# A change to a kernel

A Trainium2 kernel in raw Bass. Each change is traced through the code before it is run; then its result is given, and at the end why.

## The inputs

The reference program's inputs, by name, type and shape:

~~~text
x: float32 [512, 512]
src: int32 [8192]
dst: int32 [8192]
edge_attr_8: float32 [8192, 8]
L0_gnn_Wq: float32 [512, 512]
L0_gnn_bq: float32 [512]
L0_gnn_Wk: float32 [512, 512]
L0_gnn_bk: float32 [512]
L0_gnn_Wv: float32 [512, 512]
L0_gnn_bv: float32 [512]
L0_gnn_Wo: float32 [512, 512]
L0_gnn_bo: float32 [512]
L0_gnn_ln1_g: float32 [512]
L0_gnn_ln1_b: float32 [512]
L0_gnn_ln2_g: float32 [512]
L0_gnn_ln2_b: float32 [512]
L0_gnn_W1: float32 [512, 1024]
L0_gnn_b1: float32 [1024]
L0_gnn_W2: float32 [1024, 512]
L0_gnn_b2: float32 [512]
L1_gnn_W_l: float32 [512, 512]
L1_gnn_b_l: float32 [512]
L1_gnn_W_r: float32 [512, 512]
L1_gnn_gamma: float32 [512]
L1_gnn_beta: float32 [512]
L2_gnn_W1: float32 [512, 1024]
L2_gnn_b1: float32 [1024]
L2_gnn_W2: float32 [1024, 512]
L2_gnn_b2: float32 [512]
L3_gnn_eps: float32 []
L3_gnn_W1: float32 [512, 512]
L3_gnn_b1: float32 [512]
L3_gnn_W2: float32 [512, 512]
L3_gnn_b2: float32 [512]
L3_gnn_gamma: float32 [512]
L3_gnn_beta: float32 [512]
~~~

## The kernel

This version passes the check below. Parts that the changes do not touch are left out, as marked.

~~~python
from contextlib import ExitStack
import concourse.bass as bass
from concourse import mybir
ALU = mybir.AluOpType
ACT = mybir.ActivationFunctionType
AX = mybir.AxisListType
F32 = mybir.dt.float32
BF16 = mybir.dt.bfloat16
F16 = mybir.dt.float16
I32 = mybir.dt.int32
U32 = mybir.dt.uint32
P = 128
N = 512
D = 512
F = 1024
H = 8
DH = D // H
E = 8192
NT = N // P
FT = F // P
ET = E // P
BS = 16
NB = N // BS
BT = 3
GT = NB * BT
CAP = BT * P
REC_SLOTS = GT * P
FAR = float(1 << 20)
REC = 2 + H
LN_EPS = 1e-5
NO_EDGE = -1e30
M_FLOOR = -1e25
W_SHIFT = 60.0
TINY = 1e-37
COLS = {}
# ... lines 36 to 38 left out
N_COLS = sum(t for _, t in COLS.values())
ROWS = ("bv", "bo", "b2_0", "b2_2", "b2_3", "gamma3", "beta3")
def gnn_kernel(nc, x, src, dst, bias, eps, cols, rows, wq, wk, wv, wo, w1_0, w2_0,
               wl_t, wr_t, w1_2, w2_2, w1_3t, w2_3t, out):
    ctx = ExitStack()
    with ctx:
        def sb(name, shape, dt=F32):
            return ctx.enter_context(nc.sbuf_tensor(name, shape, dt))
        def sem(name):
            return ctx.enter_context(nc.semaphore(name))
        def k_major(w):
            return w.rearrange("(k p) n -> p k n", p=P)
# ... lines 51 to 61 left out
        row_bc = sb("row_bc", [P, len(ROWS), D])
# ... lines 63 to 66 left out
        src_i = sb("src_i", [P, ET], I32)
        src_f = sb("src_f", [P, ET])
        dst_f = sb("dst_f", [P, ET])
        blk_f = sb("blk_f", [P, ET])
        bmax = sb("bmax", [P, H])
        bmax_all = sb("bmax_all", [P, H])
        wpart = sb("wpart", [P, GT, 3, H], BF16)
        iota_n = sb("iota_n", [P, N], F16)
        iota_b = sb("iota_b", [P, NB])
        ident = sb("ident", [P, P])
        ident_b = sb("ident_b", [P, P], BF16)
        before = sb("before", [P, P])
        ones = sb("ones", [P, P])
        row_i = sb("row_i", [P, ET], I32)
        rank_f = sb("rank_f", [P, ET])
        near_i = sb("near_i", [P, ET], I32)
        near_f = sb("near_f", [P, ET])
        slot_lo = sb("slot_lo", [P, ET], I32)
        slot_hi = sb("slot_hi", [P, ET], I32)
        earlier = sb("earlier", [P, NB])
        top = sb("top", [P, 1])
# ... lines 88 to 99 left out
        rsum = sb("rsum", [P, NT, 4])
        dinv_c = sb("dinv_c", [P, NT])
        flat = big[:, :, :].rearrange("p a n -> p (a n)")
        onehot = flat[:, 0:NB * ET]
        prefix = flat[:, NB * ET:2 * NB * ET]
        keep = flat[:, 2 * NB * ET:3 * NB * ET]
        spare = flat[:, 3 * NB * ET:]
        att_b = spare[:, 0:ET * H].rearrange("p (t h) -> p t h", h=H)
        iota_i = spare[:, ET * H:ET * H + N].bitcast(I32)
        late = row_bc[:, 1:, :].rearrange("p a n -> p (a n)")
        rec = late[:, 0:ET * REC].rearrange("p (t r) -> p t r", r=REC)
        empty = late[:, ET * REC:ET * REC + GT * REC // 4]
        c2 = wslot[:, 0, :, :]
        stage = wslot[:, 1, :, :].rearrange("p t n -> p (t n)")[:, 0:2 * NT * BS * (H + 1)].rearrange(
            "p (s c) -> p s c", s=2)
        wrest = z_sb[:, :, :].rearrange("p t n -> p (t n)")[:, 0:GT * H].rearrange("p (g h) -> p g h", h=H)
        wpart_f = wpart[:, :, :, :].rearrange("p g k h -> p (g k h)").bitcast(F32)
        rcnt_bc = wpart_f[:, 0:N]
        dinv_bc = wpart_f[:, N:2 * N]
        srec = z_sb[:, :, :].rearrange("p t n -> p (t n)")[:, GT * H:GT * (H + REC)].rearrange(
            "p (g r) -> p g r", r=REC)
        wide_b = wide[:, :, :].rearrange("p a n -> p (a n)").bitcast(BF16)
        w_ring = wide_b[:, 0:2 * BT * 3 * P].rearrange("p (s k c) -> p s k c", s=2 * BT, k=3)
        i_ring = wide_b[:, 2 * BT * 3 * P:2 * BT * (3 * P + BS)].rearrange("p (s c) -> p s c", s=2 * BT)
        d_ring = wide_b[:, 2 * BT * (3 * P + BS):2 * BT * (3 * P + BS + N)].rearrange("p (s n) -> p s n", s=2 * BT)
        no_edge = wide_b[:, 0:NT * N].rearrange("p (t n) -> p t n", t=NT)
        peak = wide[:, 2:6, :]
        diag = wide[:, 6:8, :].rearrange("p s (t c) -> p s t c", t=NT)
        score = [t_sb, wslot[:, 1, :, :], wslot[:, 2, :, :]]
        w1_0s = big[:, 0:8, :].rearrange("p (k a) n -> p k (a n)", a=2)
        w2_0s = big[:, 8:16, :]
        wl_s, wr_s = big[:, 16:20, :], big[:, 20:24, :]
        w1_3s, w2_3s = big[:, 24:28, :], big[:, 28:32, :]
        w1_2s = wslot[:, 0:2, :, :].rearrange("p s (k a) n -> p (s k) (a n)", a=2)
        w2_2s = wslot[:, 2:4, :, :].rearrange("p s k n -> p (s k) n")
        c1_loop, c2_loop = q_t, k_t
        def colp(name, t):
            a, _ = COLS[name]
            return col[:, a + t:a + t + 1]
        def rowp(name):
            return row_bc[:, ROWS.index(name), :]
        bank = [ctx.enter_context(nc.psum_tensor(f"bank{i}", [P, 512], F32)) for i in range(8)]
        sorted_d = nc.dram_tensor("sorted_records", [GT * P, REC], F32)
        S = {name: sem(name) for name in (
# ... lines 144 to 146 left out
            "vector_order", "scalar_order", "pool_order",
            "consts", "eps_column", "bias_col", "empties", "ln_var", "ln_std", "ln_coef", "h_ready", "z_ready",
            "edge_sums", "edge_bases", "bias_top", "bias_top_all", "bias_low", "rec_ready", "weights_exp",
            "rows_made", "tiles_made",
            "turned", "t_ready", "q_mm", "q_ready", "k_mm", "k_ready", "v_mm", "v_ready",
            "c1_ready", "no_edge_ready", "bv_in", "earlier_ready", "index_steps", "split_steps", "round_built", "table_ready", "scatter_open", "b_out", "row_moved",
            "peak_steps", "peaks", "peak_mm", "diag_steps", "diag_ready", "floor_mm", "lowered", "wd_ready", "wd_used", "b_mm", "b_ready",
            "st_mm", "score_ready", "e_ready", "p_ready", "pv_mm", "att_ready", "bigfree", "wslotfree",
            "wo_mm", "x1h_ready", "ff1_mm", "ff1_ready", "ff2_mm",
# ... lines 156 to 161 left out
        def _(sp):
# ... lines 163 to 166 left out
            sp.dma_start(row_bc[:, 0, :], rows[0:1, :].partition_broadcast(P)).then_inc(S["bv_in"], 16)
            sp.wait_ge(S["empties"], 1)
            def clear():
                sp.dma_start(sorted_d[:, :].rearrange("(p s g) r -> p s (g r)", p=P, s=4),
                             empty.unsqueeze(1).broadcast_to([P, 4, GT * REC // 4])).then_inc(S["cleared"], 16)
            clear()
            sp.wait_ge(S["cleared"], 16)
            sp.sem_inc(S["table_ready"], 1)
            sp.dma_start(wslot[:, 3, :, :], k_major(wo)).then_inc(S["wo_in"], 16)
            sp.wait_ge(S["turned"], NT)
            sp.wait_ge(S["earlier_ready"], 1)
            rounds = sp.value_load(rounds_i[0:1, 0:1], min_val=1, max_val=E // CAP + 1)
            with nc.sync.Fori(0, rounds) as r:
                sp.wait_ge(S["round_built"], r + 1)
                sp.wait_ge(S["scattered"], 16 * ET * r + 16 * ET)
                sp.dma_start(srec.rearrange("p g r -> p (g r)"),
                             sorted_d[:, :].rearrange("(p g) r -> p (g r)", p=P)).then_inc(S["srec_in"], 16)
                sp.wait_ge(S["srec_in"], 16 * r + 16)
                clear()
                sp.wait_ge(S["cleared"], 16 * r + 32)
                sp.sem_inc(S["table_ready"], 1)
            for n in range(1, len(ROWS)):
                sp.dma_start(row_bc[:, n, :], rows[n:n + 1, :].partition_broadcast(P)
                             ).then_inc(S["rows_in"], 16)
            sp.wait_ge(S["pv_mm"], H)
            sp.dma_start(w1_0s, k_major(w1_0)).then_inc(S["w1_0_in"], 16)
            sp.dma_start(w2_0s, k_major(w2_0)).then_inc(S["w2_0_in"], 16)
            sp.dma_start(wl_s, k_major(wl_t)).then_inc(S["wl_in"], 16)
            sp.dma_start(wr_s, k_major(wr_t)).then_inc(S["wr_in"], 16)
            sp.dma_start(w1_3s, k_major(w1_3t)).then_inc(S["w1_3_in"], 16)
            sp.dma_start(w2_3s, k_major(w2_3t)).then_inc(S["w2_3_in"], 16)
            sp.wait_ge(S["c2_ready"], NT)
            sp.dma_start(w1_2s, k_major(w1_2)).then_inc(S["w1_2_in"], 16)
            sp.wait_ge(S["wo_mm"], NT)
# ... lines 201 to 206 left out
        def _(pool):
            nc.gpsimd.memset(empty, -1.0).then_inc(S["empties"], 1)
            nc.gpsimd.iota(iota_i[:, :], [[1, N]], base=0, channel_multiplier=0).then_inc(S["pool_order"], 1)
            nc.gpsimd.memset(ident[:, :], 0.0).then_inc(S["pool_order"], 1)
# ... lines 211 to 216 left out
            pool.wait_ge(S["bias_top"], 1)
            nc.gpsimd.partition_all_reduce(bmax_all[:, :], bmax[:, :], P,
                                           bass.bass_isa.ReduceOp.max).then_inc(S["bias_top_all"], 1)
            pool.wait_ge(S["rec_ready"], 2)
            pool.wait_ge(S["weights_exp"], 1)
            pool.wait_ge(S["earlier_ready"], 1)
            rounds = pool.value_load(rounds_i[0:1, 0:1], min_val=1, max_val=E // CAP + 1)
            last_row = pool.to_reg(REC_SLOTS - 1)
            with nc.gpsimd.Fori(0, rounds) as r:
                pool.wait_ge(S["table_ready"], r + 1)
                pool.wait_ge(S["rows_made"], r + 1)
                pool.sem_inc(S["scatter_open"], 1)
                for t in range(ET):
                    nc.gpsimd.indirect_dma_start(
                        out=sorted_d[:, :], out_offset=bass.IndirectOffsetOnAxis(ap=row_i[:, t:t + 1], axis=0),
                        in_=rec[:, t, :], in_offset=None, bounds_check=last_row, oob_is_err=False
                    ).then_inc(S["scattered"], 16)
                with nc.gpsimd.Fori(0, NB // 2) as i:
                    for u in range(2):
                        pool.wait_ge(S["b_out"], r * NB + i * 2 + (u + 3))
                        part = stage[:, u, :]
                        at = bass.ds(i * (2 * BS) + u * BS, BS)
                        nc.gpsimd.tensor_tensor(c2[:, :, at], c2[:, :, at],
                                                part[:, NT * P:].rearrange("p (t i) -> p t i", i=BS), ALU.add)
                        nc.gpsimd.tensor_tensor(big[:, :, at], big[:, :, at],
                                                part[:, 0:NT * P].rearrange("p (a i) -> p a i", i=BS), ALU.add
                                                ).then_inc(S["b_ready"], 1)
            pool.wait_ge(S["b_ready"], rounds * NB + 2)
            for h in range(H):
                for t in range(NT):
                    pool.wait_ge(S["e_ready"], h * NT + t + 1)
                    p = big[:, t * H + h, :]
                    nc.gpsimd.tensor_tensor(p, score[h % 3][:, t, :], p, ALU.mult).then_inc(S["p_ready"], 1)
        @block.scalar
        def _(act):
            act.dma_start(idx_src[:, :], src.rearrange("(p t) -> p t", p=P)).then_inc(S["src_in"], 16)
            act.dma_start(idx_dst[:, :], dst.rearrange("(p t) -> p t", p=P)).then_inc(S["dst_in"], 16)
            act.dma_start(att_b[:, :, :], bias.rearrange("(p t) h -> p t h", p=P)).then_inc(S["bias_in"], 16)
            act.dma_start(col[:, :], cols).then_inc(S["cols_in"], 16)
            act.dma_start(gin_c[:, :], eps.rearrange("(a b) -> a b", a=1).partition_broadcast(P)
                          ).then_inc(S["eps_in"], 16)
            def ln_std(n):
                act.wait_ge(S["ln_var"], n)
                if n == 1:
                    act.wait_ge(S["eps_column"], 1)
                nc.scalar.activation(std[:, :], mv[:, :, 1], ACT.Sqrt, bias=eps_c[:, 0:1]).then_inc(S["ln_std"], 1)
            def ln_relu(n, m, source):
                act.wait_ge(S["ln_coef"], n)
                for t in range(NT):
                    nc.scalar.activation(h_sb[:, t, :], source[:, t, :], ACT.Relu, bias=shift[:, t:t + 1],
                                         scale=rstd[:, t:t + 1]).then_inc(S["h_ready"], 1)
            def to_t(done, banks, gain=None, offset=None):
                for t in range(NT):
                    act.wait_ge(S["turned"], done + t + 1)
                    kw = {}
                    if gain:
                        kw = dict(bias=colp(offset, t), scale=colp(gain, t))
                    nc.scalar.activation(t_sb[:, t, :], bank[banks + t][:, :], ACT.Identity, **kw
                                         ).then_inc(S["t_ready"], 1)
            ln_std(1)
            ln_relu(1, 1, x_sb)
            ln_std(2)
            act.wait_ge(S["bias_low"], 1)
            nc.scalar.activation(rec[:, :, 2:REC], att_b[:, :, :], ACT.Exp).then_inc(S["weights_exp"], 1)
            act.wait_ge(S["cols_in"], 16)
            nc.scalar.mul(bq8[:, :], col[:, COLS["bq"][0]:COLS["bq"][0] + NT], DH ** -0.5
                          ).then_inc(S["scalar_order"], 1)
            to_t(0, 0, "ln1_g", "ln1_b")
            act.wait_ge(S["scalar_order"], 1)
            for t in range(NT):
                act.wait_ge(S["q_mm"], t + 1)
                nc.scalar.activation(q_t[:, t, :], bank[4 + t][:, :], ACT.Identity, bias=bq8[:, t:t + 1],
                                     scale=DH ** -0.5).then_inc(S["q_ready"], 1)
            for t in range(NT):
                act.wait_ge(S["k_mm"], t + 1)
                nc.scalar.activation(k_t[:, t, :], bank[t][:, :], ACT.Identity, bias=colp("bk", t)
                                     ).then_inc(S["k_ready"], 1)
            act.wait_ge(S["earlier_ready"], 1)
            rounds = act.value_load(rounds_i[0:1, 0:1], min_val=1, max_val=E // CAP + 1)
            act.wait_ge(S["v_mm"], NT)
            act.sem_inc(S["b_out"], 2)
            with nc.scalar.Fori(0, rounds) as r:
                with nc.scalar.Fori(0, NB // 2) as i:
                    for u in range(2):
                        act.wait_ge(S["b_mm"], r * NB + i * 2 + (u + 1))
                        act.wait_ge(S["b_ready"], r * NB + i * 2 + (u + 1))
                        nc.scalar.copy(stage[:, u, NT * P:], bank[6 + u][:, 0:NT * BS])
                        nc.scalar.copy(stage[:, u, 0:NT * P], bank[4 + u][:, :]).then_inc(S["b_out"], 1)
            for t in range(NT):
                act.wait_ge(S["c2_turned"], t + 1)
                nc.scalar.copy(c1[:, t, :], bank[4 + t][:, :]).then_inc(S["c1_ready"], 1)
            def exps(h):
                for t in range(NT):
                    act.wait_ge(S["lowered"], h * NT + t + 1)
                    nc.scalar.activation(score[h % 3][:, t, :], score[h % 3][:, t, :], ACT.Exp
                                         ).then_inc(S["e_ready"], 1)
            for h in range(H):
                for t in range(NT):
# ... lines 315 to 317 left out
                    if h == 0:
                        act.wait_ge(S["b_ready"], rounds * NB + 2)
                    nc.scalar.copy(score[h % 3][:, t, :], bank[t][:, :]).then_inc(S["score_ready"], 1)
                if h >= 2:
# ... lines 322 to 368 left out
        def _(dve):
            order = [0]
            def link(ins):
                order[0] += 1
                ins.then_inc(S["vector_order"], 1)
                dve.wait_ge(S["vector_order"], order[0])
            def mark(ins):
                order[0] += 1
                ins.then_inc(S["vector_order"], 1)
            def settle():
                dve.wait_ge(S["vector_order"], order[0])
            def statistics(source, done):
                for t in range(NT):
                    mark(nc.vector.bn_stats(stats[:, t, :], source[:, t, :]))
                settle()
                for t in range(NT):
                    last = nc.vector.bn_aggr(mv[:, t, :], stats[:, t, :])
                    if t < NT - 1:
                        mark(last)
                last.then_inc(S[done], 1)
            def ln_coef(n):
                dve.wait_ge(S["ln_std"], n)
                link(nc.vector.reciprocal(rstd[:, :], std[:, :]))
                nc.vector.scalar_tensor_tensor(out=shift[:, :], in0=mv[:, :, 0], scalar=-1.0, in1=rstd[:, :],
                                               op0=ALU.mult, op1=ALU.mult).then_inc(S["ln_coef"], 1)
                dve.wait_ge(S["ln_coef"], n)
            def ln_plain(source):
                for t in range(NT):
                    nc.vector.tensor_scalar(z_sb[:, t, :], source[:, t, :], rstd[:, t:t + 1], shift[:, t:t + 1],
                                            ALU.mult, ALU.add).then_inc(S["z_ready"], 1)
            nc.vector.memset(eps_c[:, :], LN_EPS).then_inc(S["eps_column"], 1)
            mark(nc.vector.memset(v_sb[:, :, :, DH:DH + 1], 1.0))
            mark(nc.vector.memset(keep, 1.0))
            dve.wait_ge(S["pool_order"], 1)
            mark(nc.vector.tensor_copy(iota_n[:, :], iota_i[:, :]))
            mark(nc.vector.tensor_copy(iota_b[:, :], iota_i[:, 0:NB]))
            settle()
            mark(nc.vector.memset(keep.rearrange("p (b t) -> p b t", b=NB)[:, :, 0:1], 0.0))
            dve.wait_ge(S["src_in"], 16)
            mark(nc.vector.tensor_copy(src_f[:, :], idx_src[:, :]))
            link(nc.vector.tensor_single_scalar(src_i[:, :], idx_src[:, :], 4, ALU.logical_shift_right))
            link(nc.vector.tensor_copy(blk_f[:, :], src_i[:, :]))
            oh = onehot.rearrange("p (b t) -> p b t", b=NB)
            pf = prefix.rearrange("p (b t) -> p b t", b=NB)
            link(nc.vector.tensor_tensor(oh, blk_f[:, :].unsqueeze(1).broadcast_to([P, NB, ET]),
                                         iota_b[:, :].unsqueeze(2).broadcast_to([P, NB, ET]), ALU.is_equal))
            nc.vector.tensor_tensor_scan(prefix, keep, onehot, 0.0, ALU.mult, ALU.add).then_inc(S["edge_sums"], 1)
            dve.wait_ge(S["bias_in"], 16)
            nc.vector.tensor_reduce(bmax[:, :], att_b[:, :, :].rearrange("p t h -> p h t"), AX.X, ALU.max
                                    ).then_inc(S["bias_top"], 1)
            dve.wait_ge(S["empties"], 1)
            nc.vector.scalar_tensor_tensor(out=rec[:, :, 0], in0=blk_f[:, :], scalar=-float(BS), in1=src_f[:, :],
                                           op0=ALU.mult, op1=ALU.add).then_inc(S["rec_ready"], 1)
            dve.wait_ge(S["dst_in"], 16)
            link(nc.vector.tensor_copy(dst_f[:, :], idx_dst[:, :]))
            nc.vector.tensor_copy(rec[:, :, 1], dst_f[:, :]).then_inc(S["rec_ready"], 1)
            dve.wait_ge(S["edge_bases"], 2)
            mark(nc.vector.tensor_copy(earlier[:, :], bank[7][:, 0:NB]))
            link(nc.vector.tensor_reduce(top[:, :], bank[7][:, NB:2 * NB], AX.X, ALU.max))
            link(nc.vector.tensor_scalar(over[:, :], iota_b[:, :], float(CAP), top[:, 0:1], ALU.mult, ALU.is_lt))
            link(nc.vector.tensor_reduce(rounds_f[:, :], over[:, :], AX.X, ALU.add))
            nc.vector.tensor_copy(rounds_i[:, :], rounds_f[:, :]).then_inc(S["earlier_ready"], 1)
            link(nc.vector.tensor_tensor(pf, pf, earlier[:, :].unsqueeze(2).broadcast_to([P, NB, ET]), ALU.add))
            link(nc.vector.tensor_tensor(prefix, prefix, onehot, ALU.mult))
            link(nc.vector.tensor_reduce(rank_f[:, :], prefix.rearrange("p (b t) -> p t b", b=NB), AX.X, ALU.add))
            link(nc.vector.tensor_single_scalar(rank_f[:, :], rank_f[:, :], -1.0, ALU.add))
            INDEX_STEPS = 8
            def make_rows(base):
                at = [0]
                def step(ins):
                    at[0] += 1
                    ins.then_inc(S["index_steps"], 1)
                    dve.wait_ge(S["index_steps"], base + at[0])
                if type(base) is not int:
                    dve.wait_ge(S["index_steps"], base)
                step(nc.vector.tensor_scalar(near_i[:, :], rank_f[:, :], 0.0, float(CAP - 1), ALU.max, ALU.min))
                step(nc.vector.tensor_copy(near_f[:, :], near_i[:, :]))
                step(nc.vector.tensor_single_scalar(slot_lo[:, :], near_i[:, :], P - 1, ALU.bitwise_and))
                step(nc.vector.tensor_single_scalar(slot_hi[:, :], near_i[:, :], 7, ALU.logical_shift_right))
                step(nc.vector.tensor_tensor(near_f[:, :], near_f[:, :], rank_f[:, :], ALU.not_equal))
                step(nc.vector.scalar_tensor_tensor(out=near_i[:, :], in0=slot_lo[:, :], scalar=float(GT),
                                                    in1=slot_hi[:, :], op0=ALU.mult, op1=ALU.add))
                step(nc.vector.scalar_tensor_tensor(out=near_i[:, :], in0=blk_f[:, :], scalar=float(BT),
                                                    in1=near_i[:, :], op0=ALU.mult, op1=ALU.add))
                nc.vector.scalar_tensor_tensor(out=row_i[:, :], in0=near_f[:, :], scalar=FAR, in1=near_i[:, :],
                                               op0=ALU.mult, op1=ALU.add).then_inc(S["rows_made"], 1)
                nc.vector.tensor_single_scalar(rank_f[:, :], rank_f[:, :], -float(CAP), ALU.add
                                               ).then_inc(S["index_steps"], 1)
            make_rows(0)
            dve.wait_ge(S["x_in"], 16)
            statistics(x_sb, "ln_var")
            ln_coef(1)
            dve.wait_ge(S["bias_top_all"], 1)
            link(nc.vector.tensor_single_scalar(bmax_all[:, :], bmax_all[:, :], -W_SHIFT, ALU.add))
            nc.vector.tensor_tensor(att_b[:, :, :], att_b[:, :, :],
                                    bmax_all[:, :].unsqueeze(1).broadcast_to([P, ET, H]), ALU.subtract
                                    ).then_inc(S["bias_low"], 1)
            dve.wait_ge(S["h_ready"], NT)
            statistics(h_sb, "ln_var")
            ln_coef(2)
            ln_plain(h_sb)
            dve.wait_ge(S["consts"], 1)
            mark(nc.vector.tensor_copy(ident_b[:, :], ident[:, :]))
            dve.wait_ge(S["weights_exp"], 1)
            half = NT * H // 2
            nc.vector.memset(big[:, 0:half, :], 0.0).then_inc(S["b_ready"], 1)
            nc.vector.memset(big[:, half:, :], 0.0).then_inc(S["b_ready"], 1)
            dve.wait_ge(S["q_mm"], NT)
            mark(nc.vector.memset(c2, 0.0))
            dve.wait_ge(S["bv_in"], 16)
            for t in range(NT):
                dve.wait_ge(S["v_mm"], t + 1)
                nc.vector.tensor_tensor(v_sb[:, t, :, 0:DH], bank[4 + t][:, :].rearrange("p (h d) -> p h d", h=H),
                                        rowp("bv").rearrange("p (h d) -> p h d", h=H), ALU.add
                                        ).then_inc(S["v_ready"], 1)
            settle()
            dve.sem_inc(S["round_built"], 1)
            rounds = dve.value_load(rounds_i[0:1, 0:1], min_val=1, max_val=E // CAP + 1)
            with nc.vector.Fori(0, rounds) as r:
                dve.wait_ge(S["srec_in"], 16 * r + 16)
                def split(n, ins):
                    ins.then_inc(S["split_steps"], 1)
                    dve.wait_ge(S["split_steps"], r * 4 + n)
                split(1, nc.vector.tensor_copy(wpart[:, :, 0, :], srec[:, :, 2:REC]))
                split(2, nc.vector.tensor_tensor(wrest[:, :, :], srec[:, :, 2:REC], wpart[:, :, 0, :], ALU.subtract))
                split(3, nc.vector.tensor_copy(wpart[:, :, 1, :], wrest[:, :, :]))
                split(4, nc.vector.tensor_tensor(wpart[:, :, 2, :], wrest[:, :, :], wpart[:, :, 1, :], ALU.subtract))
                make_rows(r * INDEX_STEPS + INDEX_STEPS)
                with nc.vector.Fori(0, NB // 2) as i:
                    for u in range(2 * BT):
                        g = i * (2 * BT) + u
                        own = srec[:, bass.ds(g, 1), 0]
                        dve.wait_ge(S["wd_used"], r * GT + i * (2 * BT) + (u + 1))
                        nc.vector.scalar_tensor_tensor(
                            out=w_ring[:, u, :, :].rearrange("p k (h i) -> p (k h) i", i=BS),
                            in0=iota_b[:, 0:BS].unsqueeze(1).broadcast_to([P, 3 * H, BS]), scalar=own,
                            in1=wpart[:, bass.ds(g, 1), :, :].rearrange("p g k h -> p (g k h)").unsqueeze(2)
                            .broadcast_to([P, 3 * H, BS]), op0=ALU.is_equal, op1=ALU.mult)
                        nc.vector.tensor_scalar(i_ring[:, u, :], iota_b[:, 0:BS], own, None, ALU.is_equal)
                        nc.vector.tensor_scalar(d_ring[:, u, :], iota_n[:, :], srec[:, bass.ds(g, 1), 1], None,
                                                ALU.is_equal).then_inc(S["wd_ready"], 1)
                dve.wait_ge(S["wd_ready"], r * GT + GT)
                dve.sem_inc(S["round_built"], 1)
            dve.wait_ge(S["b_ready"], rounds * NB + 2)
            for t in range(NT):
                nc.vector.tensor_scalar(no_edge[:, t, :], c2[:, t, :], 0.0, NO_EDGE, ALU.is_equal, ALU.mult
                                        ).then_inc(S["no_edge_ready"], 1)
            nc.vector.tensor_reduce(deg[:, :], c2, AX.X, ALU.add).then_inc(S["deg_ready"], 1)
            def peaks(h):
                s, k = score[h % 3], peak[:, 2 * (h % 2):2 * (h % 2) + 2, :]
                dve.wait_ge(S["score_ready"], h * NT + 2)
                if h >= 2:
                    dve.wait_ge(S["peak_mm"], h - 1)
                nc.vector.tensor_tensor(k[:, 0, :], s[:, 0, :], s[:, 1, :], ALU.max).then_inc(S["peak_steps"], 1)
                dve.wait_ge(S["score_ready"], h * NT + 4)
                nc.vector.tensor_tensor(k[:, 1, :], s[:, 2, :], s[:, 3, :], ALU.max).then_inc(S["peak_steps"], 1)
                dve.wait_ge(S["peak_steps"], 2 * h + 2)
                nc.vector.tensor_tensor(k[:, 0, :], k[:, 0, :], k[:, 1, :], ALU.max).then_inc(S["peaks"], 1)
            def diags(h):
                dve.wait_ge(S["peak_mm"], h + 1)
                m = m_col[:, h, :]
                nc.vector.tensor_reduce(m, bank[4][:, :].rearrange("p (t j) -> p t j", t=NT), AX.X, ALU.max
                                        ).then_inc(S["diag_steps"], 1)
                dve.wait_ge(S["diag_steps"], 2 * h + 1)
                nc.vector.tensor_single_scalar(m, m, M_FLOOR, ALU.max).then_inc(S["diag_steps"], 1)
                dve.wait_ge(S["diag_steps"], 2 * h + 2)
                if h >= 2:
                    dve.wait_ge(S["floor_mm"], h - 1)
                nc.vector.tensor_tensor(diag[:, h % 2, :, :], ident[:, :].unsqueeze(1).broadcast_to([P, NT, P]),
                                        m.unsqueeze(2).broadcast_to([P, NT, P]), ALU.mult
                                        ).then_inc(S["diag_ready"], 1)
            def lower(h):
                dve.wait_ge(S["floor_mm"], h + 1)
                for t in range(NT):
                    s = score[h % 3][:, t, :]
                    nc.vector.tensor_tensor(s, s, bank[5][:, :], ALU.subtract).then_inc(S["lowered"], 1)
            def normalise(h):
                dve.wait_ge(S["pv_mm"], h + 1)
                o = bank[6 + h % 2][:, 0:NT * (DH + 1)].rearrange("p (t d) -> p t d", t=NT)
                link(nc.vector.tensor_single_scalar(rsum[:, h % 2, :], o[:, :, DH], TINY, ALU.max))
                link(nc.vector.reciprocal(rsum[:, h % 2, :], rsum[:, h % 2, :]))
                nc.vector.tensor_tensor(z_sb[:, :, h * DH:(h + 1) * DH], o[:, :, 0:DH],
                                        rsum[:, h % 2, :].unsqueeze(2).broadcast_to([P, NT, DH]), ALU.mult
                                        ).then_inc(S["att_ready"], 1)
            for n in range(H + 3):
                if n >= 2 and n - 2 < H:
                    lower(n - 2)
                if n >= 3:
                    normalise(n - 3)
                if n >= 1 and n - 1 < H:
                    diags(n - 1)
                if n < H:
                    peaks(n)
            dve.wait_ge(S["rows_in"], 16 * (len(ROWS) - 1))
            for t in range(NT):
                link(nc.vector.tensor_tensor(h_sb[:, t, :], h_sb[:, t, :], rowp("bo"), ALU.add))
                dve.wait_ge(S["wo_mm"], t + 1)
                mark(nc.vector.tensor_tensor(h_sb[:, t, :], bank[4 + t][:, :], h_sb[:, t, :], ALU.add))
            settle()
            statistics(h_sb, "ln_var")
            ln_coef(3)
            ln_plain(h_sb)
            for t in range(NT):
                link(nc.vector.tensor_tensor(h_sb[:, t, :], h_sb[:, t, :], rowp("b2_0"), ALU.add))
                link(nc.vector.tensor_tensor(h_sb[:, t, :], h_sb[:, t, :], x_sb[:, t, :], ALU.add))
            for t in range(NT):
                dve.wait_ge(S["ff2_mm"], t + 1)
# ... lines 576 to 581 left out
            mark(nc.vector.reciprocal(dinv_c[:, :], dinv_c[:, :]))
            link(nc.vector.tensor_single_scalar(rcnt_bc[:, :], bank[0][:, :], 1.0, ALU.max))
            nc.vector.reciprocal(rcnt_bc[:, :], rcnt_bc[:, :]).then_inc(S["deg_ready"], 1)
            dve.wait_ge(S["eps_in"], 16)
            link(nc.vector.tensor_single_scalar(gin_c[:, :], gin_c[:, :], 1.0, ALU.add))
            for t in range(NT):
                mark(nc.vector.tensor_copy(c1_loop[:, t, :], c1[:, t, :]))
                mark(nc.vector.tensor_copy(c2_loop[:, t, :], c2[:, t, :]))
            settle()
            for t in range(NT):
# ... lines 592 to 594 left out
                nc.vector.scalar_tensor_tensor(out=c2_loop[:, t, d], in0=ident[:, :], scalar=gin_c[:, 0:1],
                                               in1=c2_loop[:, t, d], op0=ALU.mult, op1=ALU.add
                                               ).then_inc(S["c2_ready"], 1)
            dve.wait_ge(S["deg_ready"], 2)
            for t in range(NT):
                dve.wait_ge(S["agg1_mm"], t + 1)
                nc.vector.tensor_tensor(wide[:, t, :], bank[4 + t][:, :], rcnt_bc[:, :], ALU.mult
                                        ).then_inc(S["agg1_ready"], 1)
            dve.wait_ge(S["lin1_ready"], NT)
            statistics(z_sb, "bn_var")
            dve.wait_ge(S["bn_std"], 1)
            link(nc.vector.reciprocal(rstd[:, :], std[:, :]))
            g1, b1 = COLS["gamma1"][0], COLS["beta1"][0]
            link(nc.vector.tensor_tensor(rstd[:, :], rstd[:, :], col[:, g1:g1 + NT], ALU.mult))
# ... lines 609 to 651 left out
        def _(pe):
            def tile(ap, t):
                return ap[:, t * P:(t + 1) * P]
            def turn(source, first, done):
                for c in range(NT):
                    for t in range(NT):
                        last = nc.tensor.transpose(tile(bank[first + c], t), tile(source[:, t, :], c), ident[:, :])
                    last.then_inc(S[done], 1)
            def product(banks, lhs, rhs, done, first=True, stop=True):
                for m, b in enumerate(banks):
                    for k, (a, r) in enumerate(zip(lhs, rhs)):
                        last = nc.tensor.matmul(bank[b][:, :], tile(a, m), r, start=(k == 0),
                                                stop=(k == len(lhs) - 1))
                    last.then_inc(S[done], 1)
            def ks(a, n=NT):
                return [a[:, k, :] for k in range(n)]
            lo, hi = (0, 1, 2, 3), (4, 5, 6, 7)
            pe.wait_ge(S["consts"], 2)
            pe.wait_ge(S["edge_sums"], 1)
            tot = prefix.rearrange("p (b t) -> p b t", b=NB)[:, :, ET - 1]
            nc.tensor.matmul(bank[7][:, 0:NB], before[:, :], tot, start=True, stop=True).then_inc(S["edge_bases"], 1)
            nc.tensor.matmul(bank[7][:, NB:2 * NB], ones[:, :], tot, start=True, stop=True
                             ).then_inc(S["edge_bases"], 1)
            pe.wait_ge(S["z_ready"], NT)
# ... lines 676 to 685 left out
            pe.wait_ge(S["v_ready"], NT)
            pe.sem_inc(S["wd_used"], 2 * BT)
            rounds = pe.value_load(rounds_i[0:1, 0:1], min_val=1, max_val=E // CAP + 1)
            with nc.tensor.Fori(0, rounds) as r:
                with nc.tensor.Fori(0, NB // 2) as i:
                    for u in range(2):
                        pe.wait_ge(S["b_out"], r * NB + i * 2 + (u + 1))
                        for q in range(BT):
                            slot = u * BT + q
                            pe.wait_ge(S["wd_ready"], r * GT + i * (2 * BT) + (slot + 1))
                            for j in range(NT):
                                to = tile(d_ring[:, slot, :], j)
                                for k in range(3):
                                    nc.tensor.matmul(tile(bank[4 + u], j), to, w_ring[:, slot, k, :],
                                                     start=(q == j == k == 0),
                                                     stop=(q == BT - 1 and j == NT - 1 and k == 2))
                                last = nc.tensor.matmul(bank[6 + u][:, j * BS:(j + 1) * BS], to, i_ring[:, slot, :],
                                                        start=(q == j == 0), stop=False)
                            last.then_inc(S["wd_used"], 1)
                        nc.tensor.matmul(bank[6 + u][:, NT * BS:NT * BS + BS], ident_b[:, :], ident_b[:, 0:BS],
                                         start=False, stop=True).then_inc(S["b_mm"], 1)
            pe.wait_ge(S["b_ready"], rounds * NB + 2)
            turn(c2, 4, "c2_turned")
            def scores(h):
                r = slice((h % 2) * DH, (h % 2 + 1) * DH)
                for t in range(NT):
                    if h == 0:
                        pe.wait_ge(S["no_edge_ready"], t + 1)
                    else:
                        pe.wait_ge(S["score_ready"], (h - 1) * NT + t + 1)
                    b = bank[t][:, :]
                    nc.tensor.matmul(b, ident_b[:, :], no_edge[:, t, :], start=True, stop=False)
                    nc.tensor.matmul(b, k_t[r, h // 2, t * P:(t + 1) * P], q_t[r, h // 2, :], start=False,
                                     stop=True).then_inc(S["st_mm"], 1)
            def peaks_turned(h):
                pe.wait_ge(S["peaks"], h + 1)
                if h >= 1:
                    pe.wait_ge(S["diag_ready"], h)
                for t in range(NT):
                    last = nc.tensor.transpose(tile(bank[4], t), tile(peak[:, 2 * (h % 2), :], t), ident[:, :])
                last.then_inc(S["peak_mm"], 1)
            def floor_row(h):
                pe.wait_ge(S["diag_ready"], h + 1)
                if h >= 1:
                    pe.wait_ge(S["lowered"], h * NT)
                nc.tensor.matmul(bank[5][:, :], ones[:, :], diag[:, h % 2, :, :].rearrange("p t c -> p (t c)"),
                                 start=True, stop=True).then_inc(S["floor_mm"], 1)
            def weighted(h):
                pe.wait_ge(S["p_ready"], (h + 1) * NT)
                if h >= 2:
                    pe.wait_ge(S["att_ready"], h - 1)
                for m in range(NT):
                    o = bank[6 + h % 2][:, m * (DH + 1):(m + 1) * (DH + 1)]
                    for t in range(NT):
                        last = nc.tensor.matmul(o, tile(big[:, t * H + h, :], m), v_sb[:, t, h, :],
                                                start=(t == 0), stop=(t == NT - 1))
                last.then_inc(S["pv_mm"], 1)
            pe.wait_ge(S["c1_ready"], NT)
            for n in range(H + 3):
# ... lines 745 to 766 left out
            for k in range(1, NT):
                last = nc.tensor.matmul(bank[0][:, :], ones[:, :], c1[:, k, :], start=False, stop=(k == NT - 1))
            last.then_inc(S["deg_mm"], 1)
            pe.wait_ge(S["h_ready"], 2 * NT)
            pe.wait_ge(S["deg_ready"], 2)
# ... lines 772 to 800 left out
def kernel(**inputs):
# ... lines 802 to 804 left out
    def as_cols(*vectors):
        return np.ascontiguousarray(np.concatenate([np.asarray(v).reshape(-1, P) for v in vectors]).T)
# ... lines 807 to 823 left out
    for name, a in arrays.items():
        a = np.ascontiguousarray(a)
        feeds["in_" + name] = a
        args.append(nc.dram_tensor("in_" + name, a.shape, mybir.dt.from_np(a.dtype), kind="ExternalInput").ap())
    args.append(nc.dram_tensor("out_x", (N, D), F32, kind="ExternalOutput").ap())
# ... lines 829 to 832 left out
~~~

## The check

Each version is built for the chip and then run in the instruction-level simulator with its race detector on. The run must end, and the outputs must be finite and agree with the reference within bounds. A version can fail by a data race, a semaphore race, a deadlock, NaN or inf, wrong values, a read of memory that it has not written, or a refusal by the build. The simulator fills memory that was never written with NaN and refuses most reads of bytes that still belong to an earlier tile.

## Change 1, to the kernel above

~~~diff
--- before.py
+++ after.py
@@ -109,6 +109,8 @@
         late = row_bc[:, 1:, :].rearrange("p a n -> p (a n)")
         rec = late[:, 0:ET * REC].rearrange("p (t r) -> p t r", r=REC)
         empty = late[:, ET * REC:ET * REC + GT * REC // 4]
+        own_hot = late[:, ET * REC + GT * REC // 4:ET * REC + GT * REC // 4 + GT * BS // 2].bitcast(BF16).rearrange(
+            "p (g i) -> p g i", i=BS)
         c2 = wslot[:, 0, :, :]
         stage = wslot[:, 1, :, :].rearrange("p t n -> p (t n)")[:, 0:2 * NT * BS * (H + 1)].rearrange(
             "p (s c) -> p s c", s=2)
@@ -120,8 +122,7 @@
             "p (g r) -> p g r", r=REC)
         wide_b = wide[:, :, :].rearrange("p a n -> p (a n)").bitcast(BF16)
         w_ring = wide_b[:, 0:2 * BT * 3 * P].rearrange("p (s k c) -> p s k c", s=2 * BT, k=3)
-        i_ring = wide_b[:, 2 * BT * 3 * P:2 * BT * (3 * P + BS)].rearrange("p (s c) -> p s c", s=2 * BT)
-        d_ring = wide_b[:, 2 * BT * (3 * P + BS):2 * BT * (3 * P + BS + N)].rearrange("p (s n) -> p s n", s=2 * BT)
+        d_ring = wide_b[:, 2 * BT * 3 * P:2 * BT * (3 * P + N)].rearrange("p (s n) -> p s n", s=2 * BT)
         no_edge = wide_b[:, 0:NT * N].rearrange("p (t n) -> p t n", t=NT)
         peak = wide[:, 2:6, :]
         diag = wide[:, 6:8, :].rearrange("p s (t c) -> p s t c", t=NT)
@@ -185,6 +186,8 @@
                 clear()
                 sp.wait_ge(S["cleared"], 16 * r + 32)
                 sp.sem_inc(S["table_ready"], 1)
+            sp.wait_ge(S["round_built"], rounds + 1)
+            sp.wait_ge(S["b_ready"], rounds * NB + 2)
             for n in range(1, len(ROWS)):
                 sp.dma_start(row_bc[:, n, :], rows[n:n + 1, :].partition_broadcast(P)
                              ).then_inc(S["rows_in"], 16)
@@ -273,11 +276,12 @@
                         kw = dict(bias=colp(offset, t), scale=colp(gain, t))
                     nc.scalar.activation(t_sb[:, t, :], bank[banks + t][:, :], ACT.Identity, **kw
                                          ).then_inc(S["t_ready"], 1)
+            act.wait_ge(S["bias_low"], 1)
+            act.wait_ge(S["empties"], 1)
+            nc.scalar.activation(rec[:, :, 2:REC], att_b[:, :, :], ACT.Exp).then_inc(S["weights_exp"], 1)
             ln_std(1)
             ln_relu(1, 1, x_sb)
             ln_std(2)
-            act.wait_ge(S["bias_low"], 1)
-            nc.scalar.activation(rec[:, :, 2:REC], att_b[:, :, :], ACT.Exp).then_inc(S["weights_exp"], 1)
             act.wait_ge(S["cols_in"], 16)
             nc.scalar.mul(bq8[:, :], col[:, COLS["bq"][0]:COLS["bq"][0] + NT], DH ** -0.5
                           ).then_inc(S["scalar_order"], 1)
@@ -412,16 +416,21 @@
             pf = prefix.rearrange("p (b t) -> p b t", b=NB)
             link(nc.vector.tensor_tensor(oh, blk_f[:, :].unsqueeze(1).broadcast_to([P, NB, ET]),
                                          iota_b[:, :].unsqueeze(2).broadcast_to([P, NB, ET]), ALU.is_equal))
-            nc.vector.tensor_tensor_scan(prefix, keep, onehot, 0.0, ALU.mult, ALU.add).then_inc(S["edge_sums"], 1)
             dve.wait_ge(S["bias_in"], 16)
             nc.vector.tensor_reduce(bmax[:, :], att_b[:, :, :].rearrange("p t h -> p h t"), AX.X, ALU.max
                                     ).then_inc(S["bias_top"], 1)
+            nc.vector.tensor_tensor_scan(prefix, keep, onehot, 0.0, ALU.mult, ALU.add).then_inc(S["edge_sums"], 1)
             dve.wait_ge(S["empties"], 1)
             nc.vector.scalar_tensor_tensor(out=rec[:, :, 0], in0=blk_f[:, :], scalar=-float(BS), in1=src_f[:, :],
                                            op0=ALU.mult, op1=ALU.add).then_inc(S["rec_ready"], 1)
             dve.wait_ge(S["dst_in"], 16)
             link(nc.vector.tensor_copy(dst_f[:, :], idx_dst[:, :]))
             nc.vector.tensor_copy(rec[:, :, 1], dst_f[:, :]).then_inc(S["rec_ready"], 1)
+            dve.wait_ge(S["bias_top_all"], 1)
+            link(nc.vector.tensor_single_scalar(bmax_all[:, :], bmax_all[:, :], -W_SHIFT, ALU.add))
+            nc.vector.tensor_tensor(att_b[:, :, :], att_b[:, :, :],
+                                    bmax_all[:, :].unsqueeze(1).broadcast_to([P, ET, H]), ALU.subtract
+                                    ).then_inc(S["bias_low"], 1)
             dve.wait_ge(S["edge_bases"], 2)
             mark(nc.vector.tensor_copy(earlier[:, :], bank[7][:, 0:NB]))
             link(nc.vector.tensor_reduce(top[:, :], bank[7][:, NB:2 * NB], AX.X, ALU.max))
@@ -458,11 +467,6 @@
             dve.wait_ge(S["x_in"], 16)
             statistics(x_sb, "ln_var")
             ln_coef(1)
-            dve.wait_ge(S["bias_top_all"], 1)
-            link(nc.vector.tensor_single_scalar(bmax_all[:, :], bmax_all[:, :], -W_SHIFT, ALU.add))
-            nc.vector.tensor_tensor(att_b[:, :, :], att_b[:, :, :],
-                                    bmax_all[:, :].unsqueeze(1).broadcast_to([P, ET, H]), ALU.subtract
-                                    ).then_inc(S["bias_low"], 1)
             dve.wait_ge(S["h_ready"], NT)
             statistics(h_sb, "ln_var")
             ln_coef(2)
@@ -488,25 +492,29 @@
                 dve.wait_ge(S["srec_in"], 16 * r + 16)
                 def split(n, ins):
                     ins.then_inc(S["split_steps"], 1)
-                    dve.wait_ge(S["split_steps"], r * 4 + n)
+                    dve.wait_ge(S["split_steps"], r * 5 + n)
                 split(1, nc.vector.tensor_copy(wpart[:, :, 0, :], srec[:, :, 2:REC]))
                 split(2, nc.vector.tensor_tensor(wrest[:, :, :], srec[:, :, 2:REC], wpart[:, :, 0, :], ALU.subtract))
                 split(3, nc.vector.tensor_copy(wpart[:, :, 1, :], wrest[:, :, :]))
                 split(4, nc.vector.tensor_tensor(wpart[:, :, 2, :], wrest[:, :, :], wpart[:, :, 1, :], ALU.subtract))
+                nc.vector.tensor_tensor(own_hot, iota_b[:, 0:BS].unsqueeze(1).broadcast_to([P, GT, BS]),
+                                        srec[:, :, 0:1].broadcast_to([P, GT, BS]), ALU.is_equal
+                                        ).then_inc(S["split_steps"], 1)
+                dve.wait_ge(S["split_steps"], r * 5 + 5)
                 make_rows(r * INDEX_STEPS + INDEX_STEPS)
                 with nc.vector.Fori(0, NB // 2) as i:
-                    for u in range(2 * BT):
-                        g = i * (2 * BT) + u
-                        own = srec[:, bass.ds(g, 1), 0]
-                        dve.wait_ge(S["wd_used"], r * GT + i * (2 * BT) + (u + 1))
-                        nc.vector.scalar_tensor_tensor(
-                            out=w_ring[:, u, :, :].rearrange("p k (h i) -> p (k h) i", i=BS),
-                            in0=iota_b[:, 0:BS].unsqueeze(1).broadcast_to([P, 3 * H, BS]), scalar=own,
-                            in1=wpart[:, bass.ds(g, 1), :, :].rearrange("p g k h -> p (g k h)").unsqueeze(2)
-                            .broadcast_to([P, 3 * H, BS]), op0=ALU.is_equal, op1=ALU.mult)
-                        nc.vector.tensor_scalar(i_ring[:, u, :], iota_b[:, 0:BS], own, None, ALU.is_equal)
-                        nc.vector.tensor_scalar(d_ring[:, u, :], iota_n[:, :], srec[:, bass.ds(g, 1), 1], None,
-                                                ALU.is_equal).then_inc(S["wd_ready"], 1)
+                    for u in range(2):
+                        dve.wait_ge(S["wd_used"], r * GT + i * (2 * BT) + (u + 1) * BT)
+                        g = bass.ds(i * (2 * BT) + u * BT, BT)
+                        nc.vector.tensor_tensor(
+                            w_ring[:, u * BT:(u + 1) * BT, :, :].rearrange("p s k (h i) -> p s (k h) i", i=BS),
+                            own_hot[:, g, :].unsqueeze(2).broadcast_to([P, BT, 3 * H, BS]),
+                            wpart[:, g, :, :].rearrange("p g k h -> p g (k h)").unsqueeze(3)
+                            .broadcast_to([P, BT, 3 * H, BS]), ALU.mult)
+                        for q in range(BT):
+                            nc.vector.tensor_scalar(d_ring[:, u * BT + q, :], iota_n[:, :],
+                                                    srec[:, bass.ds(i * (2 * BT) + (u * BT + q), 1), 1], None,
+                                                    ALU.is_equal).then_inc(S["wd_ready"], 1)
                 dve.wait_ge(S["wd_ready"], r * GT + GT)
                 dve.sem_inc(S["round_built"], 1)
             dve.wait_ge(S["b_ready"], rounds * NB + 2)
@@ -553,12 +561,12 @@
             for n in range(H + 3):
                 if n >= 2 and n - 2 < H:
                     lower(n - 2)
-                if n >= 3:
-                    normalise(n - 3)
                 if n >= 1 and n - 1 < H:
                     diags(n - 1)
                 if n < H:
                     peaks(n)
+                if n >= 3:
+                    normalise(n - 3)
             dve.wait_ge(S["rows_in"], 16 * (len(ROWS) - 1))
             for t in range(NT):
                 link(nc.vector.tensor_tensor(h_sb[:, t, :], h_sb[:, t, :], rowp("bo"), ALU.add))
@@ -699,7 +707,7 @@
                                     nc.tensor.matmul(tile(bank[4 + u], j), to, w_ring[:, slot, k, :],
                                                      start=(q == j == k == 0),
                                                      stop=(q == BT - 1 and j == NT - 1 and k == 2))
-                                last = nc.tensor.matmul(bank[6 + u][:, j * BS:(j + 1) * BS], to, i_ring[:, slot, :],
+                                last = nc.tensor.matmul(bank[6 + u][:, j * BS:(j + 1) * BS], to, own_hot[:, bass.ds(i * (2 * BT) + slot, 1), :],
                                                         start=(q == j == 0), stop=False)
                             last.then_inc(S["wd_used"], 1)
                         nc.tensor.matmul(bank[6 + u][:, NT * BS:NT * BS + BS], ident_b[:, :], ident_b[:, 0:BS],
~~~

### Trace

1. Diff order.
 - `own_hot`: a BF16 view of `late`, [P, 96, 16].
 - `i_ring` goes; `d_ring` moves down inside `wide_b`.
 - SP: waits on `round_built` and `b_ready` before the `rows` loads.
 - ACT: the Exp into `rec` moves before `ln_std(1)`, with an added `empties` wait.
 - DVE: `bmax` reduce moves before the scan; the `bias_low` block moves before `edge_bases`.
 - DVE round: a fifth `split_steps` increment; per-half-group `w_ring` product; `wd_used` wait in threes.
 - DVE heads: `normalise(n - 3)` moves behind `peaks(n)`.
 - PE: the index matmul reads `own_hot` in place of `i_ring`.

2. Does `own_hot` fit and avoid its neighbours? `late` has 6 × 512 = 3072 words. `rec` takes 0..640 (64 × 10), `empty` takes 640..880 (96 × 10 / 4), `own_hot` takes 880..1648 (768 words = 1536 BF16 = 96 × 16). No overlap, and no growth in space.

3. `wide_b`: `w_ring` is 2 × 3 × 3 × 128 = 2304 elements and `d_ring` 6 × 512 = 3072, ending at 5376. The old end was 5472, so the rings stay within the former extent. `no_edge` and `peak` overlay them only after `dve.wait_ge(S["b_ready"], rounds * NB + 2)`. That count is the Pool's last add, behind the last `b_out`, `b_mm` and hence the last matmul.

4. Can the `rows` loads overwrite live `own_hot`? Row 2 of `row_bc` starts at word 512 of `late`, so yes without a wait. The last readers are PE matmuls of the last round. SP waits for `b_ready` at `rounds * NB + 2`: 2 from the DVE memsets plus 32 per round from Pool, each behind a `b_out`. ACT raises `b_out` after `b_mm`, carried by the identity matmul issued after the reads. The Trainium skill says matmuls complete in program order. DVE's own readings are covered by `round_built` at `rounds + 1`: one initial increment and one per round. Neither wait needs `rows_in`, so no cycle forms; the round loop has already released its final `table_ready`.

5. Early reorder. Does ACT now block something it needs? ACT waits for `bias_low` and `empties`. `bias_low` needs `bias_top_all`, from Pool behind `bias_top`, which DVE raises after `bias_in`; that DMA is issued by ACT before its compute. PE makes `edge_bases` from `edge_sums`, which DVE issues before the `bias_top_all` wait. Nothing there waits on ACT's LayerNorm. The Pool setup lines 211 to 216 are partly left out and unchanged.

6. Data under the move. The subtract writes `att_b` in place; its earlier reader, the `bmax` reduce, is complete because `bias_top_all` follows `bias_top`. `bmax_all` goes through `link`. The Exp reads `att_b` behind `bias_low`. The later memset of `big` over `att_b` still waits for `weights_exp`, and PE's reading of `prefix` is covered by `edge_bases`. What else did the late `weights_exp` imply? It implied `ln_std` 2, but `ln_coef(2)` waits on that itself. The scan's inputs `keep` and `onehot` are settled by the preceding `link`s, whose numbers follow trace order.

7. Split counts. Round 0: 1, 2, 3, 4, then `own_hot` makes 5, and the wait is `r * 5 + 5` = 5. Round 1 starts at 5 and waits 6 to 10. Every increment has its wait, on one engine.

8. Suspicion: is `own_hot` rewritten in round r while PE still reads it from round r-1? The old `i_ring` was guarded per slot by `wd_used`; the new write is guarded only by `srec_in`. DVE's `round_built` says only that the rings were filled, not used. Follow `srec_in`: SP also waits `scattered` at `16 * ET * r + 16 * ET`. Those scatters are issued by Pool after its inner loop of round r-1, whose last wait has i = 15, u = 1: (r-1) × 32 + 30 + 4 = r × 32 + 2. `b_out` starts from 2, so this count means all 32 pairs of ACT copies of round r-1, each behind its `b_mm`. So PE's last read precedes the scatter, the `srec` load and the new write. Closed by that Pool wait.

9. Ring waits. PE credits 6. i = 0: u = 0 waits 3, u = 1 waits 6, both met. i = 1, u = 0 waits 9 = 6 + 3, so the three slots of half 0 are used. i = 15, u = 1 waits 96; PE has then given 6 + 90 with slots of i = 14 finished. In round 1, i = 0, u = 0 waits 99 = 6 + 93, which is half 0 of i = 15 in round 0. Exact throughout. PE never needs a later half to finish an earlier one, so no deadlock.

10. Readiness. `w_ring` for three slots is written before the three `d_ring` instructions, each adding 1 to `wd_ready`. PE waits for slot + 1, and the first increment comes from an instruction behind the product on DVE's queue, which the Trainium skill calls strict FIFO with a drain between ops. `own_hot` itself finished before, by the split wait.

11. Operands. The product has out [P, 3, 24, 16] with k and h merging (8 × 16 = 128), in0 with steps 16, 0, 1 and in1 with steps 24, 1, 0. That is three free dims; the skill's `s3s3d3_tt` carries three 3-D patterns. All are BF16 in SBUF; 0 or 1 times a piece is exact. Slots with -1 match no index and give zeros. The matmul's moving operand is [P, 1, 16] against output [P, 16]: 16 columns each, one register offset, both operands BF16. The Trainium skill does not say whether a unit dim is refused; element counts agree.

12. Head order. `normalise(n - 3)` now follows `diags(n - 1)` and `peaks(n)`. Does `peaks(n)` depend on it? It needs `score_ready` of head n. `weighted(h)` waits for `normalise(h - 2)`, at DVE trip h + 1. PE lines 745 to 766 are left out, but `weighted(n - 2)` cannot precede `scores(n)`, since ACT issues `exps(n - 2)` after the copies of head n. Any `weighted` ahead of `scores(n)` thus has h ≤ n - 3 and needs at most DVE trip n - 2. No cycle. `rsum` keeps its `link`s, and bank 6 or 7 keeps its `att_ready` guard.

13. Weighing: no ordering, count or layout fault was found. The riskiest new access is the `own_hot` rewrite per round, closed by Pool's wait `r * NB + i * 2 + (u + 3)` before the next scatter. What remains is the builder's acceptance of the unit dim in the moving operand. A pass is forecast.

Verdict before the run: it passes the check (chance of passing: 82 in 100).

### Result

The version passed the check.

## Why change 1 passed

A near version failed with a data race:

~~~text
RaceCondition: Single-core race (core 0)
WRITE(row_bc) without proper synchronization with prior op WRITE(row_bc) which is DVE instruction #72, but this WRITE is only synchronized with DVE instructions through #63. The current op is SDMA packets on HWDGE queue of SP (qSPDynamicHW) engines 0,1,2,3,4,5,6,7,8,9,10,11,12,13,14,15 (#10 on engine 0).
Prior Instruction I-867 : DVE TensorTensor wait:S[split_steps]>=R[DVE_tmp_864] out=[dt.bfloat16@row_bc_set+2784:[[7168, 128], [1, 1536]]] in=[dt.float32@iota_b_set:[[32, 128], [0, 96], [1, 16]], dt.float32@z_sb_set+768:[[2048, 128], [10, 96], [0, 16]]] op=AluOpType.is_equal  update:S[split_steps]++1
[cut]
~~~

From that version to this one:

~~~diff
--- before.py
+++ after.py
@@ -187,4 +187,6 @@
                 sp.wait_ge(S["cleared"], 16 * r + 32)
                 sp.sem_inc(S["table_ready"], 1)
+            sp.wait_ge(S["round_built"], rounds + 1)
+            sp.wait_ge(S["b_ready"], rounds * NB + 2)
             for n in range(1, len(ROWS)):
                 sp.dma_start(row_bc[:, n, :], rows[n:n + 1, :].partition_broadcast(P)
~~~

`own_hot` occupies words 880 to 1648 of `late`, which lie in rows 2, 3 and 4 of `row_bc`. The SP loop `for n in range(1, len(ROWS))` reloads those rows. The rule comes from code and message: a DMA that rewrites the bytes must be ordered after the DVE write and the PE reads.

In the earlier kernel the indicator sat in `i_ring`, in `wide_b`. Only `rec` and `empty` shared these rows, and SP's `scattered` and `cleared` waits covered them.

SP's loop does not cover `own_hot`: DVE writes it after `srec_in`, and the loop's `round_built` wait reaches only earlier rounds. `sp.wait_ge(S["round_built"], rounds + 1)` follows the last round's DVE write. `sp.wait_ge(S["b_ready"], rounds * NB + 2)` follows Pool's last add, hence `b_out`, `b_mm` and PE's last read.

The near version lacks just these two lines. Its message names the pair: the `is_equal` DVE write at `row_bc_set+2784`, 1536 elements, against SP's DMA. In BF16 elements 2784 is word 1392, which is 512 + 880, the start of `own_hot`. DVE was synchronized only through #63, the write is #72. Either line alone was not run.

The trace in hindsight. Step 4 decided it: it saw that the row loads hit `own_hot` and named both waits. Step 13 ranked the per-round rewrite as riskier, closed rightly in step 8: (r-1) × 32 + 30 + 4 = r × 32 + 2. 

Step 10 leans on "a drain between ops" while the skill's warning that DRAIN is no data-visibility fence goes unmentioned; the simulator's pass does not settle that for the chip. Step 12's order of `exps(n - 2)` after the copies of head n rests on lines left out. The pass settles that the builder takes the unit dim of step 11 and that the reordered heads do not hang in the simulator.

To carry over. When a buffer moves into memory that a later DMA reloads, compute which rows it covers and check that the DMA's queue waits for both the last writer and the last reader on every engine.
